# Deeper layer-norm prefetch on the vector engine in the second router, plus removal of unused parameters and helpers

A Trainium2 kernel in raw Bass, reviewed for correctness before it was run.

## The reference

~~~python
import numpy as np
import jax
import jax.numpy as jnp
def _softmax(x, axis=-1):
    return jax.nn.softmax(x, axis=axis)
def _gelu(x):
    return jax.nn.gelu(x, approximate=True)
def _silu(x):
    return jax.nn.silu(x)
def _sigmoid(x):
    return jax.nn.sigmoid(x)
def _layernorm(x, axis=-1, eps=1e-05):
    m = jnp.mean(x, axis=axis, keepdims=True)
    v = jnp.var(x, axis=axis, keepdims=True)
    return (x - m) / jnp.sqrt(v + eps)
def _scatter_add(tgt, idx, src, axis=0):
    return tgt.at[idx].add(src)
def _segment_sum(src, seg, n):
    return jax.ops.segment_sum(src, seg, n)
kernel_name = 'mk_adj_ffn_d2_adj_r2_ecdef1'
def setup_inputs(seed: int=0):
    np.random.seed(seed)
    _w = jnp.asarray
    def _rec_inputs():
        import jax
        import jax.numpy as jnp
        _gk = jax.random.key(seed)
        x = -0.0002928 + 1 * jax.random.normal(jax.random.fold_in(_gk, 1), (4096, 256), jnp.float32)
        _a = jax.random.bernoulli(jax.random.fold_in(_gk, 2), 0.000488281, (4096, 4096))
        _a = jnp.logical_or(_a, jnp.swapaxes(_a, -1, -2))
        _a = jnp.logical_or(_a, jnp.eye(4096, dtype=bool))
        _af = _a.astype(jnp.float32)
        _af = _af * jax.random.uniform(jax.random.fold_in(_gk, 3), (4096, 4096), jnp.float32, 0.05, 1)
        adj = _af
        return (x, adj)
    x, adj = _rec_inputs()
    def _L0_gnn_setup():
        import jax, jax.numpy as jnp
        import numpy as np
        def _bin_sign(v):
            return jnp.sign(v)
        def _bin_sign_z(v):
            return jnp.maximum(jnp.sign(v), 0.0)
        key = jax.random.key(seed)
        k1, k2, k3 = jax.random.split(key, 3)
        N, D_IN, D_OUT = (4096, 256, 256)
        x = jax.random.normal(k1, (N, D_IN), dtype=jnp.float32)
        support = jax.random.uniform(k2, (N, N), dtype=jnp.float32)
        weight = jax.random.normal(k3, (D_OUT, D_IN), dtype=jnp.float32)
        return {'x': x, 'support': support, 'weight': weight}
    _L0_gnn_all = _L0_gnn_setup()
    _L0_gnn_in = {k: v for k, v in _L0_gnn_all.items() if k in ('weight',)}
    del _L0_gnn_all
    def _L0_ffn_setup():
        import jax, jax.numpy as jnp
        import numpy as np
        TOP_K = 6
        CAP_FACTOR = 2.0
        key = jax.random.key(seed)
        ks = jax.random.split(key, 9)
        B, S, D, F, E, SH = (4, 1024, 256, 128, 64, 2)
        return {'x': jax.random.normal(ks[0], (B, S, D), jnp.float32), 'router_w': jax.random.normal(ks[1], (E, D), jnp.float32) * 0.02, 'bias': jnp.zeros((E,), jnp.float32), 'shared_w_gate': jax.random.normal(ks[2], (SH, F, D), jnp.float32) * 0.02, 'shared_w_up': jax.random.normal(ks[3], (SH, F, D), jnp.float32) * 0.02, 'shared_w_down': jax.random.normal(ks[4], (SH, D, F), jnp.float32) * 0.02, 'w_gate': jax.random.normal(ks[5], (E, F, D), jnp.float32) * 0.02, 'w_up': jax.random.normal(ks[6], (E, F, D), jnp.float32) * 0.02, 'w_down': jax.random.normal(ks[7], (E, D, F), jnp.float32) * 0.02}
    _L0_ffn_all = _L0_ffn_setup()
    _L0_ffn_in = {k: v for k, v in _L0_ffn_all.items() if k in ('router_w', 'bias', 'shared_w_gate', 'shared_w_up', 'shared_w_down', 'w_gate', 'w_up', 'w_down')}
    del _L0_ffn_all
    def _L1_gnn_setup():
        import jax, jax.numpy as jnp
        import numpy as np
        IN_F = 256
        OUT_F = 256
        N = 4096
        key = jax.random.key(seed)
        k1, k2, k3 = jax.random.split(key, 3)
        x = jax.random.normal(k1, (N, IN_F), dtype=jnp.float32)
        graph = jax.random.uniform(k2, (N, N), dtype=jnp.float32)
        std = float(np.sqrt(2.0 / (IN_F + OUT_F)))
        weight = jax.random.normal(k3, (IN_F, OUT_F), dtype=jnp.float32) * std
        bias = jnp.zeros((OUT_F,), dtype=jnp.float32)
        return {'x': x, 'graph': graph, 'weight': weight, 'bias': bias}
    _L1_gnn_all = _L1_gnn_setup()
    _L1_gnn_in = {k: v for k, v in _L1_gnn_all.items() if k in ('weight', 'bias')}
    del _L1_gnn_all
    def _L1_ffn_setup():
        import jax, jax.numpy as jnp
        import numpy as np
        B, S, D, F, E, K = (64, 256, 256, 1024, 8, 2)
        key = jax.random.key(seed)
        k0, k1, k2, k3 = jax.random.split(key, 4)
        x = jax.random.normal(k0, (B, S, D), dtype=jnp.float32)
        Wr = jax.random.normal(k1, (D, E), dtype=jnp.float32) * D ** (-0.5)
        br = jnp.zeros((E,), dtype=jnp.float32)
        W1 = jax.random.normal(k2, (E, D, F), dtype=jnp.float32) * D ** (-0.5)
        b1 = jnp.zeros((E, F), dtype=jnp.float32)
        W2 = jax.random.normal(k3, (E, F, D), dtype=jnp.float32) * F ** (-0.5)
        b2 = jnp.zeros((E, D), dtype=jnp.float32)
        return {'x': x, 'Wr': Wr, 'br': br, 'W1': W1, 'b1': b1, 'W2': W2, 'b2': b2}
    _L1_ffn_all = _L1_ffn_setup()
    _L1_ffn_in = {k: v for k, v in _L1_ffn_all.items() if k in ('Wr', 'br', 'W1', 'b1', 'W2', 'b2')}
    del _L1_ffn_all
    return {'x': x, 'adj': adj, 'L0_gnn_weight': _L0_gnn_in['weight'], 'L0_ffn_router_w': _L0_ffn_in['router_w'], 'L0_ffn_bias': _L0_ffn_in['bias'], 'L0_ffn_shared_w_gate': _L0_ffn_in['shared_w_gate'], 'L0_ffn_shared_w_up': _L0_ffn_in['shared_w_up'], 'L0_ffn_shared_w_down': _L0_ffn_in['shared_w_down'], 'L0_ffn_w_gate': _L0_ffn_in['w_gate'], 'L0_ffn_w_up': _L0_ffn_in['w_up'], 'L0_ffn_w_down': _L0_ffn_in['w_down'], 'L1_gnn_weight': _L1_gnn_in['weight'], 'L1_gnn_bias': _L1_gnn_in['bias'], 'L1_ffn_Wr': _L1_ffn_in['Wr'], 'L1_ffn_br': _L1_ffn_in['br'], 'L1_ffn_W1': _L1_ffn_in['W1'], 'L1_ffn_b1': _L1_ffn_in['b1'], 'L1_ffn_W2': _L1_ffn_in['W2'], 'L1_ffn_b2': _L1_ffn_in['b2']}
def reference(x, adj, L0_gnn_weight, L0_ffn_router_w, L0_ffn_bias, L0_ffn_shared_w_gate, L0_ffn_shared_w_up, L0_ffn_shared_w_down, L0_ffn_w_gate, L0_ffn_w_up, L0_ffn_w_down, L1_gnn_weight, L1_gnn_bias, L1_ffn_Wr, L1_ffn_br, L1_ffn_W1, L1_ffn_b1, L1_ffn_W2, L1_ffn_b2):
    import jax
    import jax.numpy as jnp
    def _L0_gnn_ref(x, support, weight):
        import jax, jax.numpy as jnp
        import numpy as np
        def _bin_sign(v):
            return jnp.sign(v)
        def _bin_sign_z(v):
            return jnp.maximum(jnp.sign(v), 0.0)
        bw = _bin_sign(weight)
        ba = _bin_sign_z(x)
        xw = ba @ bw.T
        out = support @ xw
        return jax.nn.relu(out)
    def _L0_ffn_ref(x, router_w, bias, shared_w_gate, shared_w_up, shared_w_down, w_gate, w_up, w_down):
        import jax, jax.numpy as jnp
        import numpy as np
        TOP_K = 6
        CAP_FACTOR = 2.0
        B, S, D = x.shape
        E = router_w.shape[0]
        K = TOP_K
        N = B * S
        C = max(1, int(N * K * CAP_FACTOR / E))
        router_logits = jnp.einsum('bsd,ed->bse', x, router_w) + bias
        hg = jnp.einsum('bsd,efd->bsef', x, shared_w_gate)
        hu = jnp.einsum('bsd,efd->bsef', x, shared_w_up)
        shared_out = jnp.einsum('bsef,edf->bsd', jax.nn.silu(hg) * hu, shared_w_down)
        shared_out = shared_out / shared_w_gate.shape[0]
        router_probs = jax.nn.softmax(router_logits, axis=-1)
        topk_p, topk_i = jax.lax.top_k(router_probs, K)
        topk_p = topk_p / (jnp.sum(topk_p, axis=-1, keepdims=True) + 1e-09)
        x_flat = x.reshape(N, D)
        flat_e = topk_i.reshape(-1)
        flat_g = topk_p.reshape(-1)
        token_ids = jnp.repeat(jnp.arange(N), K)
        order = jnp.argsort(flat_e)
        se = flat_e[order]
        st = token_ids[order]
        sg = flat_g[order]
        M = se.shape[0]
        pos = jnp.arange(M)
        is_first = jnp.concatenate([jnp.ones((1,), bool), se[1:] != se[:-1]])
        group_starts = jax.lax.cummax(pos * is_first.astype(pos.dtype))
        slot = pos - group_starts
        valid = slot < C
        safe_slot = jnp.where(valid, slot, C)
        expert_in = jnp.zeros((E, C + 1, D), x.dtype).at[se, safe_slot].set(x_flat[st])
        expert_gate = jnp.zeros((E, C + 1), x.dtype).at[se, safe_slot].set(sg)
        expert_tok = jnp.full((E, C + 1), N, jnp.int32).at[se, safe_slot].set(st.astype(jnp.int32))
        expert_mask = jnp.zeros((E, C + 1), bool).at[se, safe_slot].set(valid)
        expert_in = expert_in[:, :C]
        expert_gate = expert_gate[:, :C]
        expert_tok = expert_tok[:, :C]
        expert_mask = expert_mask[:, :C]
        hg = jnp.einsum('ecd,efd->ecf', expert_in, w_gate)
        hu = jnp.einsum('ecd,efd->ecf', expert_in, w_up)
        expert_out = jnp.einsum('ecf,edf->ecd', jax.nn.silu(hg) * hu, w_down)
        fm = expert_mask.reshape(-1)
        dst = jnp.where(fm, expert_tok.reshape(-1), N)
        fg = jnp.where(fm, expert_gate.reshape(-1), jnp.zeros((), x.dtype))
        sparse = jax.ops.segment_sum(fg[:, None] * expert_out.reshape(-1, D), dst, num_segments=N + 1)[:N]
        return shared_out + sparse.reshape(B, S, D)
    def _L1_gnn_ref(x, graph, weight, bias):
        import jax, jax.numpy as jnp
        import numpy as np
        IN_F = 256
        OUT_F = 256
        N = 4096
        gt = graph.T
        deg = jnp.sum(gt, axis=1)
        d_inv_sqrt = deg ** (-0.5)
        norm = d_inv_sqrt[:, None] * gt * d_inv_sqrt[None, :]
        h = x @ weight
        y = norm @ h + bias
        return y
    def _L1_ffn_ref(x, Wr, br, W1, b1, W2, b2):
        import jax, jax.numpy as jnp
        import numpy as np
        B, S, D, F, E, K = (64, 256, 256, 1024, 8, 2)
        orig_shape = x.shape
        t = x.reshape(-1, orig_shape[-1])
        logits = t @ Wr + br
        gates = jax.nn.softmax(logits, axis=-1)
        top_vals, top_idx = jax.lax.top_k(gates, K)
        top_vals = top_vals / top_vals.sum(axis=-1, keepdims=True)
        onehot = jax.nn.one_hot(top_idx, E, dtype=t.dtype)
        combine = jnp.einsum('tk,tke->te', top_vals, onehot)
        out = jnp.zeros_like(t)
        for e in range(E):
            h = jax.nn.relu(t @ W1[e] + b1[e])
            y = h @ W2[e] + b2[e]
            out = out + combine[:, e:e + 1] * y
        return out.reshape(orig_shape)
    x = x + _L0_gnn_ref(_layernorm(x, axis=-1), adj, L0_gnn_weight)
    x = x + _L0_ffn_ref(_layernorm(x, axis=-1)[None], L0_ffn_router_w, L0_ffn_bias, L0_ffn_shared_w_gate, L0_ffn_shared_w_up, L0_ffn_shared_w_down, L0_ffn_w_gate, L0_ffn_w_up, L0_ffn_w_down)[0]
    x = x + _L1_gnn_ref(_layernorm(x, axis=-1), adj, L1_gnn_weight, L1_gnn_bias)
    x = x + _L1_ffn_ref(_layernorm(x, axis=-1)[None], L1_ffn_Wr, L1_ffn_br, L1_ffn_W1, L1_ffn_b1, L1_ffn_W2, L1_ffn_b2)[0]
    return x
_drawn_inputs = setup_inputs
def setup_inputs(seed=0):
    import zlib
    import numpy as np
    out = dict(_drawn_inputs(seed))
    spreads = {'L0_ffn_bias': (0.0, 0.8),
     'L1_gnn_bias': (0.0, 0.8),
     'L1_ffn_br': (0.0, 0.8),
     'L1_ffn_b1': (0.0, 2.0),
     'L1_ffn_b2': (0.0, 0.8)}
    factors = {'L0_ffn_router_w': 8.0,
     'L0_ffn_shared_w_gate': 8.0,
     'L0_ffn_shared_w_up': 8.0,
     'L0_ffn_shared_w_down': 8.0,
     'L0_ffn_w_gate': 8.0,
     'L0_ffn_w_up': 8.0,
     'L0_ffn_w_down': 8.0}
    for name, (base, spread) in spreads.items():
        noise = np.random.default_rng([zlib.crc32(name.encode()), seed]).standard_normal(out[name].shape)
        drawn = base * np.exp(spread * noise) if base else spread * noise
        out[name] = jnp.asarray(drawn.astype(out[name].dtype))
    for name, factor in factors.items():
        out[name] = (out[name] * factor).astype(out[name].dtype)
    return out
~~~

## The kernel before

This version passed the check below.

Parts that the change does not touch are left out, as marked.

~~~python
from contextlib import ExitStack
import numpy as np
import concourse.bass as bass
from concourse import mybir
F32 = mybir.dt.float32
F32R = mybir.dt.float32r
BF16 = mybir.dt.bfloat16
I32 = mybir.dt.int32
U32 = mybir.dt.uint32
ACT = mybir.ActivationFunctionType
ALU = mybir.AluOpType
AX = mybir.AxisListType
ds = bass.ds
P = 128
N, D = 4096, 256
NT = N // P
DC = D // P
EPS = 1e-5
E0, F0, K0 = 64, 128, 6
CAP = N * K0 * 2 // E0
RPP = CAP // P
HALF = CAP // 2
SPAN = CAP + P
SLOTS0 = E0 * SPAN + 2 * P
UNITS0 = 2 * E0
UG = 4
LISTED = UNITS0 + UG
RESULTS0 = E0 * CAP
SKIP = 1 << 17
# ... lines 30 to 35 left out
QW = 1024
NQ = N // QW
JS = 2
STEPS = NT // JS
RAW = 4
GR = STEPS // RAW
GT = QW // P
class Kernel:
    def __init__(self, nc, ctx):
        self.nc, self.ctx = nc, ctx
        self.passed = nc.alloc_semaphore(name="passed")
        self.sems = []
    def sem(self, name):
        s = self.nc.alloc_semaphore(name=name)
        self.sems.append(s)
        return s
    def clear_semaphores(self):
        self.nc.clear_and_free_semaphores(self.sems)
        self.nc.all_engine_barrier()
        self.sems = []
def wait_apart(eng, sem, value, passed):
    if not (isinstance(value, int) and value <= 0):
        eng.wait_ge(sem, value)
        eng.sem_inc(passed, 1)
def wait_from(eng, sem, value):
    if not (isinstance(value, int) and value <= 0):
        eng.wait_ge(sem, value)
def passes(eng, count):
    yield 0
    with eng.Fori(1, count) as it:
        yield it
def make_constants(k):
    nc, c = k.nc, k.ctx
    sb = lambda n, s, d: c.enter_context(nc.sbuf_tensor(n, s, d))
    k.ident = sb("ident", [P, P], F32)
    k.identb = sb("identb", [P, P], BF16)
    k.tri = sb("tri", [P, P], BF16)
    k.onesb = sb("onesb", [P, P], BF16)
    k.iota = sb("iota", [P, E0], F32)
    k.x = sb("x", [P, NT, D], F32)
    k.deg = sb("deg", [P, NT], F32)
    k.dinv = sb("dinv", [P, NT], F32)
    k.minus_half = sb("minus_half", [P, NT], F32)
def sign_features(k, x_in, w_t, xs0, xs1, y0):
    nc = k.nc
    G = NT // GT
    with ExitStack() as c:
        sb = lambda n, s, d: c.enter_context(nc.sbuf_tensor(n, s, d))
        ps = lambda n, s, d: c.enter_context(nc.psum_tensor(n, s, d))
        w_raw = sb("p1_w", [P, DC, D], F32)
        neg = sb("p1_neg", [P, DC, D], F32)
        sign_w = sb("p1_sign_w", [P, DC, D], BF16)
        total = sb("p1_total", [P, NT], F32)
        mean = sb("p1_mean", [P, NT], F32)
        pos = sb("p1_pos", [P, 2, GT, D], BF16)
        pos_t = sb("p1_pos_t", [P, 2, DC, GT * P], BF16)
        t_ps = ps("p1_t_ps", [P, 2, DC, GT * P], BF16)
        xw_ps = ps("p1_xw_ps", [P, GT, D], F32)
        x_loaded, w_sem, consts, fill = [k.sem(f"x_loaded{g}") for g in range(G)], k.sem("p1_w_loaded"), k.sem("consts"), k.sem("p1_fill")
        signed, summed, averaged, positive = k.sem("p1_signed"), k.sem("p1_summed"), k.sem("p1_averaged"), k.sem("p1_positive")
        turned, turned_out, multiplied, xw_out = k.sem("p1_turned"), k.sem("p1_turned_out"), k.sem("p1_multiplied"), k.sem("p1_xw_out")
        with nc.Block() as block:
            @block.sync
            def _(sp):
                sp.dma_start(w_raw[:], w_t.rearrange("(c p) o -> p c o", p=P)).then_inc(w_sem, 16)
                for g in range(G):
                    sp.dma_start(k.x[:, g * GT:(g + 1) * GT, :],
                                 x_in[g * GT * P:(g + 1) * GT * P, :].rearrange("(t p) d -> p t d", p=P)).then_inc(x_loaded[g], 16)
            @block.gpsimd
            def _(pool):
                pool.memset(k.ident[:], 0.0).then_inc(fill, 1)
# ... lines 107 to 119 left out
            def _(dve):
# ... lines 121 to 125 left out
                for g in range(G):
                    tiles = slice(g * GT, (g + 1) * GT)
                    dve.wait_ge(x_loaded[g], 16)
                    dve.tensor_reduce(total[:, tiles], k.x[:, tiles, :], AX.X, ALU.add).then_inc(summed, 1)
                    dve.wait_ge(summed, g + 1)
                    dve.tensor_scalar(mean[:, tiles], total[:, tiles], 1.0 / D, None, ALU.mult).then_inc(averaged, 1)
                    dve.wait_ge(averaged, g + 1)
                    if g >= 2:
# ... lines 134 to 136 left out
            def _(pe):
# ... lines 138 to 148 left out
                for g in range(G):
# ... lines 150 to 154 left out
                    for t in range(GT):
                        for d in range(DC):
                            m = pe.matmul(xw_ps[:, t, :], pos_t[:, g % 2, d, t * P:(t + 1) * P], sign_w[:, d, :],
                                          start=(d == 0 and t % 2 == 0), stop=(d == DC - 1), skip_group_check=True)
                    m.then_inc(multiplied, 1)
            @block.scalar
# ... lines 161 to 170 left out
def gnn(k, name, graph, features, finish, sum_degrees, fill=None, acc=None):
    nc = k.nc
    Q0 = 0 if acc is None else 1
    PARTS = 4
    SLOTS = 2 if len(features) > 1 else RAW
    passes = [(f, part) for f in range(len(features)) for part in range(2) if f + part < 2]
    with ExitStack() as c:
        sb = lambda n, s, d: c.enter_context(nc.sbuf_tensor(f"{name}_{n}", s, d))
        ps = lambda n, s, d: c.enter_context(nc.psum_tensor(f"{name}_{n}", s, d))
# ... lines 180 to 186 left out
        if fill is not None:
            ZR = 6
# ... lines 189 to 339 left out
def route0(k, router_t, bias, shared, xs0, y0):
    nc = k.nc
    GTR = 4
    TOK = GTR * P
    KG = K0 * GTR
    with ExitStack() as c:
        sb = lambda n, s, d: c.enter_context(nc.sbuf_tensor(f"p3_{n}", s, d))
        ps = lambda n, s, d: c.enter_context(nc.psum_tensor(f"p3_{n}", s, d))
# ... lines 348 to 382 left out
        NG = NT // GTR
        LINKS = 11 + GTR
        MASKED = 5 + GTR
        def last(r, j):
            return isinstance(r, int) and r * 2 + j == NG - 1
        def pad(eng, first):
            eng.wait_ge(rows_known, 2)
            with eng.Fori(0, E0 // 2) as i:
                rows = eng.value_load(k.rows0[0:1, ds(i * 2 + first, 1)], min_val=0, max_val=CAP)
                eng.dma_start(xs0[ds((i * 2 + first) * SPAN + rows, P), :], k.zrow[:, 0, :]).then_inc(padded, 16)
        with nc.Block() as block:
            @block.sync
            def _(sp):
# ... lines 396 to 399 left out
                for i in range(HALF // P):
                    sp.dma_start(y0[RESULTS0 + i * P:RESULTS0 + (i + 1) * P, :], k.zrow[:, 0, :]).then_inc(zero_out, 16)
                sp.wait_ge(zero_out, HALF // P * 16)
                pad(sp, 0)
                sp.wait_ge(padded, E0 * 16)
            @block.vector
            def _(dve):
# ... lines 407 to 409 left out
                dve.wait_ge(w_loaded, 48)
                def layer_norm(r, j):
                    wait_apart(dve, scattered[j], r * (16 * KG), k.passed)
                    for t in range(GTR):
# ... lines 414 to 470 left out
                for r, j in units(dve, NG, 2):
# ... lines 472 to 476 left out
                    if not last(r, j):
                        layer_norm(*moved(r, j, 1, 2))
                    hide(r, j, 1)
                    if last(r, j):
# ... lines 481 to 483 left out
                        dve.tensor_copy(k.rows0[:], counted[:, 0:E0]).then_inc(rows_known, 1)
                add_shared(NG // 2 - 1, 1)
                ONE = 4096
                steps = NG * LINKS
                def link2(*instructions):
                    nonlocal steps
# ... lines 490 to 498 left out
                for b in range(6):
                    u, v, by = ends[b % 2], ends[(b + 1) % 2], 1 << b
                    link2(dve.tensor_copy(v[:, 1:1 + by], u[:, 1:1 + by]),
                          dve.tensor_tensor(v[:, 1 + by:], u[:, 1 + by:], u[:, 1:E0 + 1 - by], ALU.add))
                dve.wait_ge(numbered, 1)
                link2(dve.tensor_tensor(beyond[:], ordinal[:, :, None].to_broadcast([P, LISTED, E0]),
# ... lines 505 to 518 left out
            def _(act):
# ... lines 520 to 522 left out
                out_turned(0, 0)
                for r, j in units(act, NG, 2):
                    n = r * 2 + j
                    for h in range(2):
                        act.wait_ge(gated, n * 2 + (h + 1))
                        wait_from(act, hidden, n * 2)
                        act.activation(sg[:, h, :], gate_ps[:], ACT.Silu).then_inc(silu_out, 1)
                    if not last(r, j):
                        out_turned(*moved(r, j, 1, 2))
                pad(act, 1)
            @block.tensor
            def _(pe):
# ... lines 535 to 542 left out
                def logits(r, j):
# ... lines 544 to 546 left out
                    for t in range(GTR):
                        for d in range(DC):
                            m = pe.matmul(lgv[:, t, :], xt[:, j, d, t * P:(t + 1) * P], wr[:, d, :],
                                          start=(t == 0 and d == 0), stop=(d == DC - 1), skip_group_check=True)
                    m.then_inc(logged, 1)
                def lift(r, j, h):
                    wait_from(pe, hidden, (r * 2 + j) * 2 + h)
                    for (out, at) in ((gate_ps, 0), (up_ps, DC * F0)):
                        for d in range(DC):
                            m = pe.matmul(out[:], wsh[:, h, at + d * F0:at + (d + 1) * F0], xt[:, j, d, :],
                                          start=(d == 0), stop=(d == DC - 1))
                    m.then_inc(gated, 1)
# ... lines 559 to 565 left out
                def lower(r, j):
# ... lines 567 to 569 left out
                    for t in range(GTR):
                        for h in range(2):
                            m = pe.matmul(down_ps[:, t, :], hid[:, h, t * P:(t + 1) * P], wsh[:, h, 2 * DC * F0:],
                                          start=(h == 0 and t % 2 == 0), stop=(h == 1), skip_group_check=True)
                    m.then_inc(lowered, 1)
                pe.wait_ge(w_loaded, 48)
                turn(0, 0)
                logits(0, 0)
                for r, j in units(pe, NG, 2):
                    lift(r, j, 0)
                    ranks(r, j)
                    lift(r, j, 1)
                    if not last(r, j):
                        turn(*moved(r, j, 1, 2))
                        logits(*moved(r, j, 1, 2))
                    else:
                        pe.wait_ge(placed, NG)
                        pe.matmul(rank_ps[:, 0:E0], k.onesb[:], before[:, GTR, :], start=True, stop=True).then_inc(totals, 1)
                    lower(r, j)
            @block.gpsimd
            def _(pool):
                pool.iota(ordinal[:], pattern=[[1, LISTED]], base=0, channel_multiplier=0, allow_small_or_imprecise_dtypes=True).then_inc(numbered, 1)
                for it in passes(pool, NG // 2):
                    for s in range(2):
                        n = it * 2 + s
                        wait_apart(pool, slotted, n + 1, k.passed)
                        for kk in range(K0):
                            for t in range(GTR):
                                pool.indirect_dma_start(xs0, bass.IndirectOffsetOnAxis(ap=slot_i[:, s, kk, t:t + 1], axis=0),
                                                        xn[:, s, t, :], None, bounds_check=SLOTS0 - 1, oob_is_err=False
                                                        ).then_inc(scattered[s], 16)
                for s in range(2):
                    pool.wait_ge(scattered[s], NG // 2 * KG * 16)
UN = 8
def units(eng, total, un=UN):
    for j in range(un):
        yield 0, j
    with eng.Fori(1, total // un - 1) as it:
        for j in range(un):
            yield it, j
    for j in range(un):
        yield total // un - 1, j
def at(r, j):
    return r * UN + j
def moved(r, j, by, un=UN):
    return r + (j + by) // un, (j + by) % un
def split_products(pe, out, left, right, first, last):
    for n, (a, b) in enumerate(((0, 0), (0, 1), (1, 0))):
        m = pe.matmul(out, left[a], right[b], start=(first and n == 0), stop=(last and n == 2), skip_group_check=True)
    return m
def listed_units(eng, last, total=UNITS0):
    for j in range(UG):
        yield 0, j
    with eng.Fori(1, total // UG) as it:
        with eng.If(it <= last):
            for j in range(UG):
                yield it, j
def experts0(k, weights, xs0, y0):
    nc = k.nc
    RH = HALF // P
    WN = 3 * D
    LOADS = (1 + RH) * 16
    with ExitStack() as c:
        sb = lambda n, s, d: c.enter_context(nc.sbuf_tensor(f"p4_{n}", s, d))
        ps = lambda n, s, d: c.enter_context(nc.psum_tensor(f"p4_{n}", s, d))
        sem = lambda n: k.sem(f"p4_{n}")
        pair = lambda n, s: [sb(n + "_high", s, F32R), sb(n + "_low", s, F32R)]
        xe = sb("xe", [P, UG, RH, D], F32)
        we = sb("we", [P, UG, WN], F32)
        w = pair("w", [P, UG, WN])
        xt = pair("xt", [P, 2, DC, HALF])
        sg = sb("sg", [P, 2, HALF], F32)
# ... lines 642 to 648 left out
        turned, xt_high, xt_low, w_high, w_low, lifted, silu_out, hidden, hid_high, hid_low, lowered, y_out, cleared, zeros_out = [
            sem(n) for n in ("turned", "xt_high", "xt_low", "w_high", "w_low", "lifted", "silu_out", "hidden", "hid_high",
                             "hid_low", "lowered", "y_out", "cleared", "zeros_out")]
        xs_v = xs0.rearrange("(n p) d -> n p d", p=P)
        y_v = y0.rearrange("(n i p) d -> n p i d", i=RH, p=P)
        number = lambda r, j: r * UG + j
        after = lambda r, j: moved(r, j, 1, UG)
        second = lambda r, j: moved(r, j, 2, UG)
        def last_group(eng):
            return eng.value_load(k.last_group0[0:1, 0:1], min_val=0, max_val=UNITS0 // UG - 1)
        def unit(eng, m):
            code = eng.value_load(k.units0[0:1, ds(m, 1)], min_val=0, max_val=E0 * 4096 - 1)
            return (code >> 12).with_bounds(min_val=0, max_val=E0 - 1), ((code >> 10) & 3).with_bounds(min_val=0, max_val=2), (code & 1023).with_bounds(min_val=0, max_val=CAP)
        with nc.Block() as block:
            @block.sync
            def _(sp):
                last = last_group(sp)
                def load(r, j):
                    m = number(r, j)
                    e, half, rows = unit(sp, m)
                    if not isinstance(r, int) or r >= 1:
                        wait_apart(sp, turned, m - (UG - 1), k.passed)
                        wait_apart(sp, w_low, m - (UG - 1), k.passed)
# ... lines 672 to 681 left out
            def _(pe):
# ... lines 683 to 709 left out
                for r, j in listed_units(pe, last):
                    turn(*after(r, j))
                    lift(r, j)
                    if not (isinstance(r, int) and j == 0):
                        lower(*moved(r, j, -1, UG))
                lower(last, UG - 1)
            @block.vector
# ... lines 717 to 794 left out
def combine_and_project(k, y, a, acc):
    nc = k.nc
    GTR = 4
    NG = NT // GTR
    SG = GTR // JS
    with ExitStack() as c:
        sb = lambda n, s, d: c.enter_context(nc.sbuf_tensor(f"p5_{n}", s, d))
        ps = lambda n, s, d: c.enter_context(nc.psum_tensor(f"p5_{n}", s, d))
# ... lines 803 to 821 left out
        with nc.Block() as block:
# ... lines 823 to 853 left out
            def _(dve):
# ... lines 855 to 892 left out
                def variance(m):
                    dve.wait_ge(squared, m * GTR + GTR)
                    dve.tensor_scalar(var[:, tiles(m)], squares[:, tiles(m)], 1.0 / D, EPS, ALU.mult, ALU.add).then_inc(scaled, 1)
                def layer_norm(m):
                    dve.wait_ge(meant, m + 1)
                    dve.wait_ge(rstd_out, m + 1)
# ... lines 899 to 985 left out
def combine(k, y, out):
    nc = k.nc
    R = 4
    with ExitStack() as c:
        sb = lambda n, s, d: c.enter_context(nc.sbuf_tensor(f"p9_{n}", s, d))
# ... lines 991 to 1025 left out
def route1(k, router, bias, xs1):
    nc = k.nc
    GTR = 4
    NG = NT // GTR
    with ExitStack() as c:
        sb = lambda n, s, d: c.enter_context(nc.sbuf_tensor(f"p7_{n}", s, d))
        ps = lambda n, s, d: c.enter_context(nc.psum_tensor(f"p7_{n}", s, d))
# ... lines 1033 to 1063 left out
        with nc.Block() as block:
            MASKED = 2 * NT + 1 + K1 + 5 + 1 + 2 * 5
            def last(r, j):
                return isinstance(r, int) and r * 2 + j == NG - 1
            @block.sync
            def _(sp):
# ... lines 1070 to 1072 left out
            def _(act):
                for it in passes(act, NG // 2):
                    for s in range(2):
                        n = it * 2 + s
# ... lines 1077 to 1081 left out
            def _(pe):
# ... lines 1083 to 1089 left out
                turn(0, 0)
                for r, j in units(pe, NG, 2):
                    n = r * 2 + j
                    if not last(r, j):
                        turn(*moved(r, j, 1, 2))
                    pe.wait_ge(xt_out, n + 1)
                    for t in range(GTR):
                        for d in range(DC):
                            m = pe.matmul(lg_ps[:, j, t * E1:(t + 1) * E1], xt[:, j, d, t * P:(t + 1) * P], wr[:, d, :],
                                          start=(t == 0 and d == 0), stop=(d == DC - 1), skip_group_check=True)
                    m.then_inc(logged, 1)
                pe.wait_ge(chain, MASKED)
                flat = lambda a: a.rearrange("p t e -> p (t e)")
                pe.matmul(rank_ps[:, 0:NT * E1], k.tri[:], flat(mask[:]), start=True, stop=False)
                pe.matmul(rank_ps[:, 0:NT * E1], k.onesb[:], flat(prefix[1][:, 0:NT, :]), start=False, stop=True).then_inc(ranked, 1)
                pe.matmul(count_ps[:, 0:E1], k.onesb[:], prefix[1][:, NT, :], start=True, stop=True).then_inc(ranked, 1)
            @block.vector
            def _(dve):
                dve.wait_ge(loaded, 32)
                def layer_norm(r, j):
                    n = r * 2 + j
                    if not isinstance(r, int) or n >= 2:
                        dve.wait_ge(turned, n - 1)
                    for t in range(GTR):
                        tile = n * GTR + t
                        dve.tensor_scalar(k.xring[:, j, t, :], k.x[:, tile, :], k.mean[:, ds(tile, 1)], k.rstd[:, ds(tile, 1)],
                                          ALU.subtract, ALU.mult).then_inc(normed, 1)
                    dve.wait_ge(normed, n * GTR + GTR)
                    dve.tensor_copy(xn[:, ds(n * GTR, GTR), :], k.xring[:, j, :, :]).then_inc(scored, 1)
                layer_norm(0, 0)
                for r, j in units(dve, NG, 2):
                    n = r * 2 + j
                    if not last(r, j):
                        layer_norm(*moved(r, j, 1, 2))
                    dve.wait_ge(logged, n + 1)
                    dve.tensor_tensor(logits[:, ds(n * GTR, GTR), :], lg_ps[:, j, 0:GTR * E1].rearrange("p (t e) -> p t e", e=E1),
                                      bias_sb[:, None, :].to_broadcast([P, GTR, E1]), ALU.add).then_inc(scored, 1)
                dve.wait_ge(scored, 2 * NG)
                links = 0
                def link(*steps):
                    nonlocal links
                    for step in steps:
                        step.then_inc(chain, 1)
                    links += len(steps)
                    dve.wait_ge(chain, links)
                link(*[dve.max(top[:, t, :], logits[:, t, :]) for t in range(NT)])
                link(*[dve.max_index(topi[:, t, :], top[:, t, :], logits[:, t, :]) for t in range(NT)])
                link(dve.tensor_copy(idx[:], topi[:, :, 0:K1]))
                link(*[dve.tensor_tensor(onehot[:, i, :, :], k.iota[:, None, 0:E1].to_broadcast([P, NT, E1]),
                                         idx[:, :, i:i + 1].to_broadcast([P, NT, E1]), ALU.is_equal) for i in range(K1)])
                link(dve.tensor_tensor(mask[:], onehot[:, 0, :, :], onehot[:, 1, :, :], ALU.add), dve.memset(prefix[0][:, 0:1, :], 0.0),
                     dve.memset(prefix[1][:, 0:1, :], 0.0), dve.memset(ends[0][:, 0:1], 0.0), dve.memset(ends[1][:, 0:1], 0.0))
                link(dve.tensor_copy(prefix[0][:, 1:, :], mask[:]))
                for b in range(5):
                    a, z2, by = prefix[b % 2], prefix[(b + 1) % 2], 1 << b
                    link(dve.tensor_copy(z2[:, 1:1 + by, :], a[:, 1:1 + by, :]),
                         dve.tensor_tensor(z2[:, 1 + by:, :], a[:, 1 + by:, :], a[:, 1:NT + 1 - by, :], ALU.add))
                assert links == MASKED
                dve.wait_ge(ranked, 2)
                link(dve.tensor_scalar(count[:], count_ps[:, 0:E1], float(T1 - 1), None, ALU.add))
                link(dve.tensor_copy(count_i[:], count[:]))
                link(dve.tensor_single_scalar(tiles_i[:], count_i[:], T1.bit_length() - 1, ALU.arith_shift_right))
                link(dve.tensor_copy(ends[0][:, 1:], tiles_i[:]))
                for b in range(3):
                    a, z2, by = ends[b % 2], ends[(b + 1) % 2], 1 << b
                    link(dve.tensor_copy(z2[:, 1:1 + by], a[:, 1:1 + by]),
                         dve.tensor_tensor(z2[:, 1 + by:], a[:, 1 + by:], a[:, 1:E1 + 1 - by], ALU.add))
                end = ends[1]
                dve.wait_ge(numbered, 1)
# ... lines 1159 to 1175 left out
            def _(pool):
                pool.iota(ordinal[:], pattern=[[1, LISTED1]], base=0, channel_multiplier=0, allow_small_or_imprecise_dtypes=True).then_inc(numbered, 1)
                pool.wait_ge(placed, 1)
                for t in range(NT):
                    for i in range(K1):
                        pool.indirect_dma_start(xs1, bass.IndirectOffsetOnAxis(ap=k.slots1[:, t, i:i + 1], axis=0), xn[:, t, :], None,
                                                bounds_check=SLOTS1 - 1, oob_is_err=False).then_inc(scattered, 16)
                pool.wait_ge(scattered, 16 * NT * K1)
def experts1(k, weights, b1, b2, xs1, y1):
    nc = k.nc
    UT = UG
    TR = T1 // P
    W1, W2 = DC * F1, FB1 * D
    PAIRS = FB1 // 2
    with ExitStack() as c:
        sb = lambda n, s, d: c.enter_context(nc.sbuf_tensor(f"p8_{n}", s, d))
        ps = lambda n, s, d: c.enter_context(nc.psum_tensor(f"p8_{n}", s, d))
# ... lines 1193 to 1207 left out
        turned, xt_high, xt_low, w1_high, w1_low, w2_high, w2_low, lifted, relu_out, h_high, h_low, lowered, y_out = [
            sem(n) for n in ("turned", "xt_high", "xt_low", "w1_high", "w1_low", "w2_high", "w2_low", "lifted", "relu_out",
                             "h_high", "h_low", "lowered", "y_out")]
        xs_v = xs1.rearrange("(n p r) d -> n p (r d)", p=P, r=TR)
        y_v = y1.rearrange("(n p r) d -> n p (r d)", p=P, r=TR)
        def uses(r, j):
            return r * (UT // 2) + j // 2 + 1
        def last_group(eng):
            return eng.value_load(k.last_group1[0:1, 0:1], min_val=0, max_val=NT1 // UT - 1)
        def first(r, j):
            return isinstance(r, int) and r == 0 and j == 0
        with nc.Block() as block:
            @block.sync
            def _(sp):
                last = last_group(sp)
                def load(r, j):
# ... lines 1224 to 1227 left out
                    fresh = {}
                    if not isinstance(r, int) or m >= 2:
                        before = sp.value_load(k.owner1[0:1, ds(m - 2, 1)], min_val=0, max_val=E1 - 1)
                        fresh = dict(bounds_check="skip_entire_dma", cond=(owner != before))
# ... lines 1232 to 1235 left out
                    sp.dma_start(raw1[:, s, :], weights[expert, :, 0:W1].rearrange("a p n -> p (a n)"), **fresh).then_inc(w1_loaded[s], 16)
                    if not isinstance(r, int) or m >= UT:
                        wait_apart(sp, y_out, m - (UT - 1), k.passed)
                    sp.dma_start(bias1[:, j, :], b1[expert, :, :].rearrange("a p n -> p (a n)")).then_inc(bias_loaded[j], 16)
# ... lines 1240 to 1244 left out
                for r, j in listed_units(sp, last, NT1):
                    load(*moved(r, j, 1, UT))
                wait_apart(sp, bias_loaded[0], last * 32 + 64, k.passed)
                wait_apart(sp, w2_loaded[0], last * 32 + 48, k.passed)
            @block.tensor
            def _(pe):
# ... lines 1251 to 1258 left out
                def lift(r, j):
# ... lines 1260 to 1262 left out
                    for p in range(PAIRS):
                        if not first(r, j):
                            pe.wait_ge(relu_out, m * PAIRS + (p + 1 - PAIRS))
                        for q in range(2):
                            f = p * 2 + q
                            for d in range(DC):
                                t = split_products(pe, h_ps[:, p, q, :], [a[:, s, d * F1 + f * P:d * F1 + (f + 1) * P] for a in w1],
                                                   [a[:, s, d, :] for a in xt], d == 0 and q == 0, d == DC - 1)
                        t.then_inc(lifted, 1)
                def lower(r, j):
                    m, s = r * UT + j, j % 2
                    pe.wait_ge(w2_low, m + 1)
                    if not isinstance(r, int) or m >= 2:
                        pe.wait_ge(y_out, m - 1)
                    for p in range(PAIRS):
                        pe.wait_ge(h_low, m * PAIRS + (p + 1))
                        for q in range(2):
                            f = p * 2 + q
                            for i in range(TR):
                                t = split_products(pe, down_ps[:, s, i, :], [a[:, s, p, q, i * P:(i + 1) * P] for a in h_parts],
                                                   [a[:, s, f * D:(f + 1) * D] for a in w2], f == 0 and i == 0, f == FB1 - 1)
                    t.then_inc(lowered, 1)
                last = last_group(pe)
                turn(0, 0)
                for r, j in listed_units(pe, last, NT1):
                    turn(*moved(r, j, 1, UT))
                    lift(r, j)
                    if not first(r, j):
                        lower(*moved(r, j, -1, UT))
                lower(last, UT - 1)
            @block.scalar
            def _(act):
                def high_w1(r, j):
                    m, s = r * UT + j, j % 2
                    act.wait_ge(w1_loaded[s], uses(r, j) * 16)
                    if not isinstance(r, int) or m >= 2:
                        act.wait_ge(lifted, m * PAIRS - PAIRS)
                    for d in range(DC):
# ... lines 1301 to 1305 left out
                def relus(r, j):
                    m = r * UT + j
                    act.wait_ge(bias_loaded[j], r * 32 + 32)
                    for p in range(PAIRS):
                        act.wait_ge(lifted, m * PAIRS + (p + 1))
                        if not first(r, j):
                            act.wait_ge(h_low, m * PAIRS + (p + 1 - PAIRS))
                        for q in range(2):
                            t = act.activation(h[:, p, q, :], h_ps[:, p, q, :], ACT.Relu, bias=bias1[:, j, p * 2 + q:p * 2 + q + 1])
                        t.then_inc(relu_out, 1)
                def high_w2(r, j):
                    m, s = r * UT + j, j % 2
                    act.wait_ge(w2_loaded[s], uses(r, j) * 16)
                    if not isinstance(r, int) or m >= 2:
                        act.wait_ge(lowered, m - 1)
                    act.activation(w2[0][:, s, :], raw2[:, s, :], ACT.Copy).then_inc(w2_high, 1)
# ... lines 1322 to 1324 left out
                for r, j in listed_units(act, last, NT1):
                    high_w1(*moved(r, j, 1, UT))
                    high_turned(*moved(r, j, 1, UT))
                    relus(r, j)
                    high_w2(r, j)
            @block.vector
            def _(dve):
# ... lines 1332 to 1351 left out
                def results(r, j):
                    m, s = r * UT + j, j % 2
                    dve.wait_ge(lowered, m + 1)
                    dve.wait_ge(bias_loaded[j], r * 32 + 32)
                    if not isinstance(r, int) or m >= 2:
                        dve.wait_ge(stored[s], uses(r, j) * 16 - 16)
                    dve.tensor_tensor(y[:, s, :, :], down_ps[:, s, :, :], bias2[:, j, None, :].to_broadcast([P, TR, D]), ALU.add).then_inc(y_out, 1)
                last = last_group(dve)
                low_w1(0, 0)
                low_turned(0, 0)
                for r, j in listed_units(dve, last, NT1):
                    if not isinstance(r, int) or r * UT + j >= 2:
                        results(*moved(r, j, -2, UT))
                    low_w1(*moved(r, j, 1, UT))
                    low_turned(*moved(r, j, 1, UT))
                    split_hidden(r, j)
                    low_w2(r, j)
                results(last, UT - 2)
                results(last, UT - 1)
            @block.gpsimd
            def _(pool):
                last = last_group(pool)
                pool.memset(zero[:], 0.0).then_inc(zeroed, 1)
                pool.wait_ge(zeroed, 1)
                with pool.Fori(UG, NT1) as n:
                    pool.dma_start(y_v[ds(n, 1), :, :].rearrange("a p n -> p (a n)"), zero[:],
                                   bounds_check="skip_entire_dma", cond=(last * UG + UG <= n)).then_inc(zeros_out, 16)
                for r, j in listed_units(pool, last, NT1):
                    wait_apart(pool, y_out, r * UT + (j + 1), k.passed)
                    pool.dma_start(y_v[ds(r * UT + j, 1), :, :].rearrange("a p n -> p (a n)"),
                                   y[:, j % 2, :, :].rearrange("p r d -> p (r d)")).then_inc(stored[j % 2], 16)
                for s in range(2):
                    wait_apart(pool, stored[s], last * 32 + 32, k.passed)
                pool.wait_ge(zeros_out, (NT1 - UG) * 16)
def build(nc, a, out, stop=99):
    xs0 = nc.dram_tensor("sent0", [SLOTS0, D], F32).ap()
    y0 = nc.dram_tensor("results0", [RESULTS0 + HALF, D], F32).ap()
    xs1 = nc.dram_tensor("sent1", [SLOTS1, D], F32).ap()
    y1 = nc.dram_tensor("results1", [NT1 * T1, D], F32).ap()
    with ExitStack() as ctx:
        k = Kernel(nc, ctx)
        make_constants(k)
        sb = lambda c, n, s, d: c.enter_context(nc.sbuf_tensor(n, s, d))
        k.mean, k.rstd = sb(ctx, "mean", [P, NT], F32), sb(ctx, "rstd", [P, NT], F32)
        with ExitStack() as c:
            k.xw = sb(c, "xw", [P, NT, D], F32R)
            sign_features(k, a["x"], a["gnn0_t"], xs0, xs1, y0)
            def add_rows(dve, q, rows, finished):
                x = k.x[:, q * GT:(q + 1) * GT, :]
                dve.tensor_tensor(x, x, rows, ALU.add).then_inc(finished, 1)
            gnn(k, "p2", a["adj_t"], [k.xw], add_rows, True)
        with ExitStack() as c2, ExitStack() as c:
            k.g_high, k.g_low = sb(c2, "g_high", [P, NT, D], F32R), sb(c2, "g_low", [P, NT, D], F32R)
            k.rows0 = sb(c, "rows0", [P, E0], I32)
            k.slots0, k.gates0 = sb(c, "slots0", [P, NT, K0], U32), sb(c, "gates0", [P, NT, K0], F32)
            k.logits0, k.tops0, k.zrow = sb(c, "logits0", [P, NT, E0], F32), sb(c, "tops0", [P, NT, K0], F32), sb(c, "zrow", [P, RPP // 2, D], F32)
            k.units0, k.last_group0 = sb(c, "units0", [P, LISTED], I32), sb(c, "last_group0", [P, 1], I32)
            route0(k, a["router0_t"], a["bias0"], a["shared0"], xs0, y0)
            experts0(k, a["experts0"], xs0, y0)
            k.clear_semaphores()
            acc = c2.enter_context(nc.psum_tensor("acc", [P, 4, 512], F32))
            combine_and_project(k, y0, a, acc)
            c.close()
            def add_scaled(dve, q, rows, finished):
                for t in range(GT):
                    tile = q * GT + t
                    m = dve.scalar_tensor_tensor(out=k.x[:, tile, :], in0=rows[:, t, :], scalar=k.dinv[:, tile:tile + 1], in1=k.x[:, tile, :],
                                                 op0=ALU.mult, op1=ALU.add)
                m.then_inc(finished, 1)
            gnn(k, "p6", a["adj"], [k.g_high, k.g_low], add_scaled, False, fill=[xs1], acc=acc)
        with ExitStack() as c:
            k.slots1, k.gates1 = sb(c, "slots1", [P, NT, K1], U32), sb(c, "gates1", [P, NT, K1], F32)
            k.owner1, k.last_group1, k.xring = sb(c, "owner1", [P, LISTED1], I32), sb(c, "last_group1", [P, 1], I32), sb(c, "xring", [P, 2, 4, D], F32)
            route1(k, a["router1"], a["bias1"], xs1)
            experts1(k, a["experts1"], a["b1"], a["b2"], xs1, y1)
            combine(k, y1, out)
def kernel(**inputs):
# ... lines 1429 to 1434 left out
    arrays = {
        "x": i["x"],
        "adj": i["adj"],
        "adj_t": i["adj"].T,
        "gnn0_t": i["L0_gnn_weight"].T,
        "router0_t": i["L0_ffn_router_w"].T,
        "bias0": i["L0_ffn_bias"],
# ... lines 1442 to 1455 left out
    aps = {n[3:]: nc.dram_tensor(n, v.shape, mybir.dt.from_np(v.dtype), kind="ExternalInput").ap() for n, v in arrays.items()}
    out = nc.dram_tensor("out", (N, D), F32, kind="ExternalOutput").ap()
    build(nc, aps, out)
    r = run_bass_kernel_spmd(nc, [arrays], core_ids=[0])
    return r.results[0]["out"]
~~~

## The change

In `route1` the vector engine now normalises two token groups before the loop and then stays two groups ahead. The transposes on the tensor engine should therefore find their input ready instead of waiting behind the bias add of an earlier group. The two slots of `k.xring` and the existing `turned` wait carry the deeper prefetch. The rest is tidying: unused arguments of `sign_features` and `build`, the `UN` default and the helper `at` are removed.

~~~diff
--- before.py
+++ after.py
@@ -75,9 +75,9 @@
     k.x = sb("x", [P, NT, D], F32)
     k.deg = sb("deg", [P, NT], F32)
     k.dinv = sb("dinv", [P, NT], F32)
     k.minus_half = sb("minus_half", [P, NT], F32)
-def sign_features(k, x_in, w_t, xs0, xs1, y0):
+def sign_features(k, x_in, w_t):
     nc = k.nc
     G = NT // GT
     with ExitStack() as c:
         sb = lambda n, s, d: c.enter_context(nc.sbuf_tensor(n, s, d))
@@ -599,20 +599,17 @@
                                                         xn[:, s, t, :], None, bounds_check=SLOTS0 - 1, oob_is_err=False
                                                         ).then_inc(scattered[s], 16)
                 for s in range(2):
                     pool.wait_ge(scattered[s], NG // 2 * KG * 16)
-UN = 8
-def units(eng, total, un=UN):
+def units(eng, total, un):
     for j in range(un):
         yield 0, j
     with eng.Fori(1, total // un - 1) as it:
         for j in range(un):
             yield it, j
     for j in range(un):
         yield total // un - 1, j
-def at(r, j):
-    return r * UN + j
-def moved(r, j, by, un=UN):
+def moved(r, j, by, un):
     return r + (j + by) // un, (j + by) % un
 def split_products(pe, out, left, right, first, last):
     for n, (a, b) in enumerate(((0, 0), (0, 1), (1, 0))):
         m = pe.matmul(out, left[a], right[b], start=(first and n == 0), stop=(last and n == 2), skip_group_check=True)
@@ -1116,12 +1113,13 @@
                                           ALU.subtract, ALU.mult).then_inc(normed, 1)
                     dve.wait_ge(normed, n * GTR + GTR)
                     dve.tensor_copy(xn[:, ds(n * GTR, GTR), :], k.xring[:, j, :, :]).then_inc(scored, 1)
                 layer_norm(0, 0)
+                layer_norm(0, 1)
                 for r, j in units(dve, NG, 2):
                     n = r * 2 + j
-                    if not last(r, j):
-                        layer_norm(*moved(r, j, 1, 2))
+                    if not (isinstance(r, int) and r == NG // 2 - 1):
+                        layer_norm(r + 1, j)
                     dve.wait_ge(logged, n + 1)
                     dve.tensor_tensor(logits[:, ds(n * GTR, GTR), :], lg_ps[:, j, 0:GTR * E1].rearrange("p (t e) -> p t e", e=E1),
                                       bias_sb[:, None, :].to_broadcast([P, GTR, E1]), ALU.add).then_inc(scored, 1)
                 dve.wait_ge(scored, 2 * NG)
@@ -1382,9 +1380,9 @@
                                    y[:, j % 2, :, :].rearrange("p r d -> p (r d)")).then_inc(stored[j % 2], 16)
                 for s in range(2):
                     wait_apart(pool, stored[s], last * 32 + 32, k.passed)
                 pool.wait_ge(zeros_out, (NT1 - UG) * 16)
-def build(nc, a, out, stop=99):
+def build(nc, a, out):
     xs0 = nc.dram_tensor("sent0", [SLOTS0, D], F32).ap()
     y0 = nc.dram_tensor("results0", [RESULTS0 + HALF, D], F32).ap()
     xs1 = nc.dram_tensor("sent1", [SLOTS1, D], F32).ap()
     y1 = nc.dram_tensor("results1", [NT1 * T1, D], F32).ap()
@@ -1394,9 +1392,9 @@
         sb = lambda c, n, s, d: c.enter_context(nc.sbuf_tensor(n, s, d))
         k.mean, k.rstd = sb(ctx, "mean", [P, NT], F32), sb(ctx, "rstd", [P, NT], F32)
         with ExitStack() as c:
             k.xw = sb(c, "xw", [P, NT, D], F32R)
-            sign_features(k, a["x"], a["gnn0_t"], xs0, xs1, y0)
+            sign_features(k, a["x"], a["gnn0_t"])
             def add_rows(dve, q, rows, finished):
                 x = k.x[:, q * GT:(q + 1) * GT, :]
                 dve.tensor_tensor(x, x, rows, ALU.add).then_inc(finished, 1)
             gnn(k, "p2", a["adj_t"], [k.xw], add_rows, True)
~~~

## The check

The check is the build for the chip, then a run in the instruction-level simulator with its race detector on. The run must end, and the outputs must be finite and agree with the reference within bounds. The ways it can end:

A. it passes
B. a data race: two accesses to the same memory (SBUF, PSUM or DRAM) that nothing orders, a PSUM bank conflict among them
C. a semaphore race: a wait that different increments can meet, or an increment or clear that is not ordered with a wait and can change what the wait sees
D. deadlock or hang: instructions wait on each other for ever, whether the build finds the cycle, the simulator stops, or the run times out
E. NaN or inf turns up in an output or on the way
F. wrong values: finite, but they differ from the reference by more than the check allows
G. a read of memory that was never written or still holds another tile's data, or an access out of bounds
H. the build refuses the kernel: no space, an operand or instruction that the hardware rules do not allow, or a check of the builder such as low-precision accumulation
I. the chip stops the program with an error

## The review, before the run

**Tidying.** Every visible call of `units` and `moved` passes its unroll count (2, UG or UT). The `at` in `route0`'s `lift` is a loop variable, not the deleted helper. `build(nc, aps, out)` fits the new signature. Only a use in the omitted lines could break, and that would surface at once.

**Trip counts.** NG = 8, so `units(dve, NG, 2)` yields r = 0, then r = 1 and 2 from the Fori, then r = 3. The prologue normalises groups 0 and 1. The loop calls `layer_norm(r + 1, j)` for r = 0, 1, 2, which covers groups 2 to 7 once each. `scored` still ends at 8 + 8 = 16, which matches `dve.wait_ge(scored, 2 * NG)`.

**`k.xring`, two slots.** Group m overwrites the slot of group m-2. The guard `dve.wait_ge(turned, n - 1)` means that the transposes of m-2 have finished. The copy into `xn` reads the old contents earlier on the same engine, with a later `normed` wait in between. This is safe.

**Deadlock.** Normalising group m needs the transposes of m-2, which need only the normalisation of m-2 and earlier tensor work. No cycle is visible.

**`t_ps` and `xt`.** The order of tensor and scalar work is unchanged. `turn` for n+1 still follows the `xt_out` wait of trip n-1.

**`lg_ps`, two slots, the place to trust least.** The tensor engine writes `lg_ps[:, j, ...]` for group n. The vector engine reads that slot in the bias add, here called score(n). Before group n is written, score(n-2) must be over. The only visible wait ahead of these matmuls is `pe.wait_ge(xt_out, n + 1)`, which says nothing of the vector engine. The slot's release is therefore indirect: `turn` waits for the normalisation, whose place in the vector queue implies that earlier scores are done.

Old vector order: LN0, LN1, score0, LN2, score1, ..., LN7, score6, score7. LN(m) follows score(m-2). Group n's matmuls come after `turn` of n, so LN(n) alone already covered score(n-2), including on the last trip.

New vector order: LN0, LN1, LN2, score0, LN3, score1, ..., LN7, score5, score6, score7. LN(m) now follows only score(m-3).

- Groups 2 to 6: the tensor engine issues `turn` of n+1 before the matmuls of n. LN(n+1) follows score(n-2), so the order holds with no slack. For n = 6, LN7 follows score4.
- Group 7: `if not last(r, j):` skips `turn`. The newest normalisation awaited is LN7, which is now queued before score5. Group 7 writes slot 1, the same slot that score5 reads.

The remaining wait, `xt_out >= 8`, comes from the scalar engine's copy of the transposes. That copy depends on tensor work and not on score5. `logged` runs from the tensor engine to the vector engine, and `scored` is visibly awaited only by the vector engine itself. The tensor engine's `chain` wait comes after the loop. So score5's read of `lg_ps[:, 1]` and group 7's matmuls into the same PSUM bank are unordered.

In simulated time score5 would probably finish first: it reads 32 columns, while the tensor engine must still do `turn` of 7, the matmuls of 6 and a wait on the scalar copy. The values would then be right, but a detector that follows happens-before must object. The Trainium skill's PSUM page says the hardware does not arbitrate same-bank access from two engines, but raises an error.

A hidden wait on `scored` inside `turn` could close this. The omitted seven lines are enough for a definition, one wait, two loops, the transpose and the increment, with one line to spare. That wait is most naturally on `normed`.

**Bank sharing between slots.** Slots 0 and 1 were already usable together on the old last trip (score6 beside group 7's matmuls), so separate banks are likely.

**Numerics and uninitialised reads.** The arithmetic and the set of written elements are unchanged.

Chances: A 12, B 80, C 2, D 2, E 0.5, F 1, G 1, H 1, I 0.5.

Forecast: B

## The result

The version failed with a data race.

~~~text
PsumBankConflict: PSUM bank conflict (core 0): PE WRITE(p7_lg_ps) and the earlier DVE READ(p7_lg_ps) both use PSUM bank 5, partitions 0-31, and nothing orders them: the earlier instruction is DVE instruction #1290 and engine PE is only synchronized with DVE instructions through #1288. Two engines may not access one 2048-byte PSUM bank within the same 32-partition quadrant at the same time, reads included and whether or not their bytes overlap (here partitions 0-127 on DVE and 0-127 on PE): the bank is one single-ported RAM per partition and the hardware does not arbitrate. On trn2 the NEFF runs to completion and NRT reports TRAINIUM_NC_ERROR_TYPE_PSUM_COLLISION (NRT_EXEC_COMPLETED_WITH_ERR, code 1004), a colliding read can return corrupted data and a colliding Activation or DVE write is mostly dropped; measured for every pairing of a PE write, an Activation read or write and a DVE read or write in one block, clean across quadrants and across banks. Order the two with a semaphore wait, or put them on different banks. (neuron-cc's scheduler fences such pairs, in a pass concourse does not run; Tile serializes the accesses to each PSUM bank.)
Prior Instruction I-9570 : DVE TensorTensor out=[dt.float32@p7_logits_set:R[DVE_tmp_9577][[256, 128], [1, 32]]] in=[dt.float32@p7_lg_ps_set+512:[[1024, 128], [1, 32]], dt.float32@p7_bias_set:[[8, 128], [0, 4], [1, 8]]] op=AluOpType.add  update:S[p7_scored]++1
Current Instruction I-9361 :  PE Matmult wait:S[p7_xt_out]>=8 out=[dt.float32@p7_lg_ps_set+512:[[1024, 128], [1, 8]]] in=[dt.float32@p7_wr_set:[[16, 128], [1, 8]], dt.float32@p7_xt_set+1024:[[2048, 128], [1, 128]]] start_tensor_calc=True stop_tensor_calc=False tile_size=(128, 128) tile_position=(0, 0) 
~~~

## The repair

A later version passed the same check. Against the failing version:

~~~diff
--- before.py
+++ after.py
@@ -1084,18 +1084,19 @@
                         for d in range(DC):
                             m = pe.transpose(t_ps[:, j, d, t * P:(t + 1) * P], k.xring[:, j, t, d * P:(d + 1) * P], k.ident[:])
                     m.then_inc(turned, 1)
                 turn(0, 0)
                 for r, j in units(pe, NG, 2):
                     n = r * 2 + j
                     if not last(r, j):
                         turn(*moved(r, j, 1, 2))
                     pe.wait_ge(xt_out, n + 1)
+                    wait_from(pe, scored, n * 2)
                     for t in range(GTR):
                         for d in range(DC):
                             m = pe.matmul(lg_ps[:, j, t * E1:(t + 1) * E1], xt[:, j, d, t * P:(t + 1) * P], wr[:, d, :],
                                           start=(t == 0 and d == 0), stop=(d == DC - 1), skip_group_check=True)
                     m.then_inc(logged, 1)
                 pe.wait_ge(chain, MASKED)
                 flat = lambda a: a.rearrange("p t e -> p (t e)")
                 pe.matmul(rank_ps[:, 0:NT * E1], k.tri[:], flat(mask[:]), start=True, stop=False)
                 pe.matmul(rank_ps[:, 0:NT * E1], k.onesb[:], flat(prefix[1][:, 0:NT, :]), start=False, stop=True).then_inc(ranked, 1)
~~~

## Why

**The buffer.** `p7_lg_ps` has two slots. In both instructions of the message the offset is `+512` in float32 and the row stride is 1024. So each slot is one 2048-byte bank, and both instructions use slot 1, the slot of the odd groups.

**The two instructions.** The matmul carries `wait:S[p7_xt_out]>=8`. The code waits for `n + 1`, so this is group n = 7. The DVE read is a bias add whose output address is held in a register, which fits the `Fori` body (r = 1 or 2). With j = 1 that leaves group 3 or 5. By the order below, group 3's add is far behind what PE has already awaited, so the read is group 5's add.

**What ordered the slot before.** No visible line ahead of these matmuls made PE wait for the bias adds. The order came from queue position on DVE: `turn` of a group can run only after that group is normalised, and whatever DVE queued ahead of that normalisation is then done.

In the old loop, `layer_norm(*moved(r, j, 1, 2))` normalised group n+1, and then the loop added the bias of group n. The normalisation of group m therefore followed the add of group m-2, which is the last reader of group m's slot.

**What the change did.** `layer_norm(0, 1)` and `layer_norm(r + 1, j)` move every normalisation from group 2 on ahead of one more bias add in DVE's queue. The last add queued ahead of the normalisation of m is now that of m-3.

For groups 2 to 6, PE still runs `turn` of n+1 before the matmuls of n. The normalisation of n+1 follows the add of n-2, so the order just holds.

For group 7, `if not last(r, j):` skips `turn`. The newest normalisation PE has awaited is group 7's, which DVE runs before the add of group 5. The remaining wait, `pe.wait_ge(xt_out, n + 1)`, says nothing about that add.

The tool's numbers fit this. PE is synchronised through DVE #1288 and the read is #1290. After the last `tensor_scalar` of a normalisation come one `tensor_copy` and then the bias add, two instructions later.

**The repair.** It adds `wait_from(pe, scored, n * 2)` before the matmuls. `scored` rises by one for each normalisation's `tensor_copy` and one for each bias add, all on DVE:

- normalisations 0, 1, 2 give 3, and add 0 gives 4;
- normalisation 3 gives 5, and add 1 gives 6;
- this continues to normalisation 7 at 13 and add 5 at 14;
- adds 6 and 7 bring it to 16.

The add of n-2 is thus exactly increment 2n, and group 7 waits for 14. That is a true reuse wait on the slot, so the line cures the race and does not merely quiet the checker. For n = 0, `wait_from` emits nothing.

The wait adds no cycle. Add 5 needs group 5's matmuls, and normalisation 7 needs `turned` at 6; PE has issued both before it reaches group 7. The later version passed.

The removed arguments, the `UN` default and `at` have nothing to do with the failure.

**Not settled.** The message does not tell how close in time the two accesses came. Most of `turn`, including its wait, is left out. That it waits on `normed` is inferred from the #1288 figure.

## On a chip

It could do harm: the Trainium skill's PSUM page states that a TensorE write and a VectorE read of one bank and quadrant at the same time are not arbitrated, raise `PSUM_COLLISION` and can return wrong data to the reader. A matmul that ran wholly before the delayed bias add would also replace group 5's logits with group 7's, by the code. Whether the two would meet on a chip is not shown; by the code the read stands two instructions after normalisation 7 on DVE and might usually finish first.

## The review in hindsight

The review was right in letter, buffer and trip. The deciding step was writing out the old and new DVE queue orders and stating the invariant that had changed: "LN(m) now follows only score(m-3)." It then tested that against each trip instead of stopping at the steady state, where the order still holds. That led to the one trip on which `turn` is skipped, and so to "score5's read of `lg_ps[:, 1]` and group 7's matmuls".

The tool names the same slot and the same wait, `p7_xt_out` at 8. The review's main open doubt, a wait on `scored` hidden in the left-out lines of `turn`, was stated as a doubt and weighed. The repair, which adds such a wait before the matmuls, agrees with how it was resolved. The guess that the slots lie in separate banks is confirmed by the printed offset. No real flaw stands out.

## What to carry to other kernels

When a prefetch is made deeper, list every buffer whose reuse was ordered only by where an instruction stood in another engine's queue, not just the buffer being prefetched. Here `k.xring` had its own wait and stayed safe, while a PSUM slot downstream lost its order for the last group. Work through the last trip on its own, since a step skipped there may have carried the ordering. A PSUM slot that one engine writes and another reads is best given its own wait on the reader's semaphore, with the value counted from all increments, after checking that those increments come in one known order (here all are on DVE).
